# A change to a kernel

A Trainium2 kernel in raw Bass. Each change is traced through the code before it is run; then its result is given, and at the end why.

## The inputs

From the reference program:

~~~python
kernel_name = 'mk_gnn_resnorm_d1_gnn_r8_41c574'
_drawn_inputs = setup_inputs
def setup_inputs(seed: int=0):
    np.random.seed(seed)
    _w = jnp.asarray
    def _rec_inputs():
        import jax
        import jax.numpy as jnp
        _gk = jax.random.key(seed)
        x = -0.0003713 + 1 * jax.random.normal(jax.random.fold_in(_gk, 1), (6250, 128), jnp.float32)
        _s = jax.random.randint(jax.random.fold_in(_gk, 2), (50000,), 0, 6250, jnp.int32)
        _d = jax.random.randint(jax.random.fold_in(_gk, 3), (50000,), 0, 6250, jnp.int32)
        _loop = jnp.arange(6250, dtype=jnp.int32)
        src = jnp.concatenate([_s, _d, _loop])
        dst = jnp.concatenate([_d, _s, _loop])
        _o = jnp.argsort(dst, stable=True)
        src = src[_o]
        dst = dst[_o]
        edge_attr_128 = 9.41057e-06 + 1 * jax.random.normal(jax.random.fold_in(_gk, 12), (106250, 128), jnp.float32)
        return (x, src, dst, edge_attr_128)
    x, src, dst, edge_attr_128 = _rec_inputs()
    def _L0_gnn_setup():
        import jax, jax.numpy as jnp
        import numpy as np
        N_NODES = 12500
        N_EDGES = 200000
        D_NODE = 128
        D_EDGE = 128
        D_GLOB = 16
        D_HID = 256
        N_GRAPHS = 64
        key = jax.random.key(seed)
        ks = jax.random.split(key, 8)
        x = jax.random.normal(ks[0], (N_NODES, D_NODE), dtype=jnp.float32)
        edge_index = jax.random.randint(ks[1], (2, N_EDGES), 0, N_NODES, dtype=jnp.int64)
        edge_attr = jax.random.normal(ks[2], (N_EDGES, D_EDGE), dtype=jnp.float32)
        u = jax.random.normal(ks[3], (N_GRAPHS, D_GLOB), dtype=jnp.float32)
        batch = jnp.sort(jax.random.randint(ks[4], (N_NODES,), 0, N_GRAPHS, dtype=jnp.int64))
        d_in = D_NODE + D_EDGE + D_GLOB
        W1 = jax.random.normal(ks[5], (d_in, D_HID), dtype=jnp.float32) / np.sqrt(d_in)
        b1 = jnp.zeros((D_HID,), dtype=jnp.float32)
        W2 = jax.random.normal(ks[6], (D_HID, D_NODE), dtype=jnp.float32) / np.sqrt(D_HID)
        b2 = jnp.zeros((D_NODE,), dtype=jnp.float32)
        return {'x': x, 'edge_index': edge_index, 'edge_attr': edge_attr, 'u': u, 'batch': batch, 'W1': W1, 'b1': b1, 'W2': W2, 'b2': b2}
    _L0_gnn_all = _L0_gnn_setup()
    _L0_gnn_in = {k: v for k, v in _L0_gnn_all.items() if k in ('u', 'W1', 'b1', 'W2', 'b2')}
    del _L0_gnn_all
    return {'x': x, 'src': src, 'dst': dst, 'edge_attr_128': edge_attr_128, 'L0_gnn_u': _L0_gnn_in['u'], 'L0_gnn_W1': _L0_gnn_in['W1'], 'L0_gnn_b1': _L0_gnn_in['b1'], 'L0_gnn_W2': _L0_gnn_in['W2'], 'L0_gnn_b2': _L0_gnn_in['b2']}
def setup_inputs(seed=0):
    import zlib
    import numpy as np
    out = dict(_drawn_inputs(seed))
    spreads = {'L0_gnn_b1': (0.0, 0.31), 'L0_gnn_b2': (0.0, 0.1)}
    factors = {}
    for name, (base, spread) in spreads.items():
        noise = np.random.default_rng([zlib.crc32(name.encode()), seed]).standard_normal(out[name].shape)
        drawn = base * np.exp(spread * noise) if base else spread * noise
        out[name] = jnp.asarray(drawn.astype(out[name].dtype))
    for name, factor in factors.items():
        out[name] = (out[name] * factor).astype(out[name].dtype)
    return out
~~~

## The kernel

This version passes the check below. Parts that the changes do not touch are left out, as marked.

~~~python
from contextlib import ExitStack
import concourse.bass as bass
from concourse import mybir
ALU = mybir.AluOpType
ACT = mybir.ActivationFunctionType
AX_X = mybir.AxisListType.X
F32 = mybir.dt.float32
I32 = mybir.dt.int32
P = 128
WIN = 32
R = 3
C = 4
ROWS = 128
TILES = C * R
SPAN = P
EDGES_WIN = R * ROWS
EDGES_GRP = C * EDGES_WIN
# ... lines 18 to 24 stand in the diff
J = BLOCK // P
EPS = 1e-5
# ... lines 27 to 35 stand in the diff
    n_edges = edges.shape[0]
    d_glob = u.shape[1]
    hid = w1.shape[1]
    m_chunks = hid // P
    assert d == P and hid % P == 0 and w1.shape[0] == 2 * d + d_glob
# ... lines 41 to 50 left out
    n_big = 10
    late0 = n_big * BLOCK
    half = BLOCK // 2
# ... lines 54 to 57 left out
    pieces = [(b * BLOCK, P, J) for b in range(n_big)]
    pieces += [(late0 + h * half, P, J // 2) for h in range(3)]
    pieces += [(odd0, odd_nodes, 1), (n_nodes - 2 * P, P, 1), (n_nodes - P, P, 1)]
    n_pieces = len(pieces)
    A, B, C_, ODD, E, END = range(n_big, n_pieces)
    LAST = n_big - 1
    x_slot = [sum(p[2] for p in pieces[:n]) for n in range(n_pieces)]
    x_slots = sum(p[2] for p in pieces)
    complete_at = COMPLETE_AT + [n_grp]
    assert len(complete_at) == n_pieces
# ... lines 68 to 105 stand in the diff
    gen_blocks = agg_cols // BLOCK
    gen_x = n_nodes // P
    gen_odd = n_nodes - gen_x * P
    gen_cut = gen_odd // 16 * 16
    with ExitStack() as ctx:
        def sb(name, shape, dt=F32):
            return ctx.enter_context(nc.sbuf_tensor(name, shape, dt))
        def psum(name, shape):
            return ctx.enter_context(nc.psum_tensor(name, shape, F32))
# ... lines 115 to 118 left out
        sums = sb("sums", [P, 2, PAIR, d])
# ... lines 120 to 143 left out
        w1_x = sb("w1_x", [P, hid])
# ... lines 145 to 147 left out
        b1_col = sb("b1_col", [P, m_chunks])
        bias = sb("bias", [P, m_chunks])
        w2_sb = sb("w2_sb", [P, m_chunks, d])
        b2_rows = sb("b2_rows", [P, d])
        half_b2 = sb("half_b2", [P, d])
# ... lines 153 to 159 stand in the diff
        stats = sb("stats", [P, x_slots, 6])
        mean_var = sb("mean_var", [P, x_slots, 2])
        eps_col = sb("eps_col", [P, 1])
        std = sb("std", [P, x_slots])
        rstd = sb("rstd", [P, x_slots])
# ... lines 165 to 172 stand in the diff
        def rows(n, buffer):
            _, p, j = pieces[n]
            return buffer[0:p, x_slot[n]:x_slot[n] + j]
        def hidden_bank(n, m):
# ... lines 177 to 183 stand in the diff
        def part_cols(k):
            return slice(late_cols(late_parts[k][0]).start, late_cols(late_parts[k][-1]).stop)
        def hidden_out(n, m):
            _, p, j = pieces[n]
# ... lines 188 to 194 stand in the diff
        weights_landed = sem("weights_landed")
        edges_landed = [sem(f"edges_landed{i}") for i in range(SLOTS)]
        x_landed = [sem(f"x_landed{k}") for k in range(len(turns))]
# ... lines 198 to 211 left out
        batch_copied = sem("batch_copied")
        batch_turned = sem("batch_turned")
        group_added = sem("group_added")
# ... lines 215 to 218 left out
        rel_cols_ready = sem("rel_cols_ready")
        place_ready = sem("place_ready")
        x_turned = sem("x_turned")
        x_t_ready = sem("x_t_ready")
        late_x_summed = sem("late_x_summed")
        late_x_kept = sem("late_x_kept")
        late_added = sem("late_added")
        hidden_summed = sem("hidden_summed")
        hidden_ready = sem("hidden_ready")
        out_summed = sem("out_summed")
        xb_ready = sem("xb_ready")
        y_ready = sem("y_ready")
        stats_ready = sem("stats_ready")
        moments_ready = sem("moments_ready")
        std_ready = sem("std_ready")
        rstd_ready = sem("rstd_ready")
        normalized = sem("normalized")
        late_normalized = sem("late_normalized")
# ... lines 237 to 242 left out
        gen_added = sem("gen_added")
# ... lines 244 to 270 left out
        def _(sp):
            dst_full = dst[0:full_grp * EDGES_GRP].rearrange("(g c e) -> g c e", c=C, e=EDGES_WIN)
            sp.dma_start(dst_rows[0:pad0], dst_full[0:pad0]).then_inc(dst_landed, 16)
            def load_group(g):
                slot = g % SLOTS
# ... lines 276 to 282 left out
                at = g * EDGES_GRP
# ... lines 284 to 288 left out
                src = edges[at:at + rest_rows * R, :].rearrange("(p r) f -> p (r f)", r=R)
                t = rest_wins * R
                to = edge_ring[0:rest_rows, slot, t:t + R].rearrange("p r f -> p (r f)")
                cut = rest_rows // 16 * 16
                sp.dma_start(to[0:cut], src[0:cut]).then_inc(edges_landed[slot], 16)
                sp.dma_start(to[cut:rest_rows], src[cut:rest_rows]).then_inc(edges_landed[slot], 16)
                sp.dma_start(edge_ring[rest_rows:rest_rows + 1, slot, t:t + rest_tiles],
                             edges[n_edges - rest_tiles:n_edges, :].rearrange("(o r) f -> o r f", o=1)
                             ).then_inc(edges_landed[slot], 16)
# ... lines 298 to 302 left out
            def load_x_late(k):
                n = A + k
                landed = x_landed[n_big + min(k // 2, 2)]
                if n == ODD:
                    for r0, r1 in ((0, odd_cut), (odd_cut, odd_nodes)):
                        sp.dma_start(x_all[r0:r1, x_slot[n]], x[odd0 + r0:odd0 + r1, :]).then_inc(landed, 16)
                    return
                node0, p, j = pieces[n]
                sp.dma_start(rows(n, x_all).rearrange("p j f -> p (j f)"),
                             x[node0:node0 + p * j, :].rearrange("(p j) f -> p (j f)", j=j)).then_inc(landed, 16)
# ... lines 313 to 317 left out
            for g in range(1, n_grp):
# ... lines 319 to 326 stand in the diff
                src = x_all[0:p, x_slot[n0]:x_slot[n0] + (n1 - n0) * j].rearrange("p (n j) f -> p n (j f)", j=j)
                to = out[node0:node0 + nodes, :].rearrange("(n p j) f -> p n (j f)", p=p, j=j)
                cut = p if p == P else odd_cut
                sp.dma_start(to[0:cut], src[0:cut]).then_inc(stored, 16)
                if cut < p:
                    sp.dma_start(to[cut:p], src[cut:p]).then_inc(stored, 16)
            def wait_scaled(n):
                if n in pool_scaled:
                    sp.wait_ge(late_normalized, n - pool_scaled.start + 1)
                else:
                    sp.wait_ge(normalized, sum(m not in pool_scaled for m in range(n + 1)))
            wait_scaled(LAST - 1)
# ... lines 339 to 344 left out
            with sp.If(general > 0):
                sp.wait_ge(stored, 16 * n_stores)
                sp.sem_inc(gen_start, 1)
                step = GEN_TILES * P
                flat = edge_ring[:].rearrange("p s r f -> p (s r) f")
                at = gen_steps * step
                sp.dma_start(flat[0:gen_rest, GEN_TILES], edges[at:n_edges, :]).then_inc(gen_landed, 16)
                sp.dma_start(gen_dst[0:gen_rest, GEN_TILES:GEN_TILES + 1],
                             dst[at:n_edges].rearrange("(e o) -> e o", o=1)).then_inc(gen_landed, 16)
                with sp.Fori(0, gen_steps) as s:
                    sp.wait_ge(gen_tile_used, gen_blocks * (1 + GEN_TILES * s))
# ... lines 356 to 377 left out
        def _(pool):
# ... lines 379 to 397 left out
            def add_half_b2(k):
                pool.wait_ge(x_turned, k + 1)
                for n in turns[k][1]:
                    _, p, j = pieces[n]
                    xn = rows(n, x_all)
                    nc.gpsimd.tensor_tensor(xn, xn, half_b2[0:p].unsqueeze(1).broadcast_to([p, j, d]),
                                            ALU.add).then_inc(xb_ready, 1)
            def scale_rows(n):
                _, p, j = pieces[n]
                pool.wait_ge(rstd_ready, n + 1)
                for slot in range(x_slot[n], x_slot[n] + j):
# ... lines 409 to 415 stand in the diff
                for n in pool_scaled:
                    if scale_step[n] == b:
                        scale_rows(n)
        @block.scalar
        def _(act):
            nc.scalar.preload_act_table(ACT.Sqrt)
            loads = [
                (w1_x[:], w1[0:d, :]),
# ... lines 424 to 434 left out
            for to, src in loads:
                act.dma_start(to, src, allow_slow_non_contiguous=True).then_inc(weights_landed, 16)
            lt = local_t[:].rearrange("p (g t) -> p t g", t=TILES)
            t0 = 0
            for n, ps in enumerate(turned_to):
                act.wait_ge(local_turned, n + 1)
                t1 = min(t0 + per_bank, TILES)
                last = nc.scalar.copy(lt[0:ROWS, t0:t1],
                                      ps[0:ROWS, 0:(t1 - t0) * n_grp].rearrange("p (t g) -> p t g", g=n_grp))
                t0 = t1
            last.then_inc(local_t_ready, 1)
            def copy_batch(b):
                k = len(groups(b))
                act.wait_ge(group_summed, batch_first[b + 1])
# ... lines 449 to 455 stand in the diff
                act.wait_ge(x_turned, k + 1)
                if 2 <= part[0] < n_big:
                    act.wait_ge(hidden_summed, m_chunks * (part[0] - 1))
                at = 0
                for n in part:
                    _, p, j = pieces[n]
                    to = x_t[:, n % 2] if n < n_big else x_t_late[:, late_cols(n)]
                    last = nc.scalar.copy(to.rearrange("f (p j) -> f j p", j=j),
# ... lines 464 to 486 stand in the diff
            def root(n):
                _, p, _ = pieces[n]
# ... lines 489 to 497 stand in the diff
                if b == 1:
                    act.wait_ge(bias_summed, 1)
                    for m in range(m_chunks):
                        last = nc.scalar.activation(bias[:, m:m + 1], out_ps[:, m:m + 1], ACT.Identity,
# ... lines 502 to 522 stand in the diff
                act.wait_ge(gen_start, 1)
                def gen_piece(n, p):
                    act.wait_ge(gen_x_turned, n + 1)
                    nc.scalar.copy(x_t[:, 0, 0:p], xt_ps[:, 0:p]).then_inc(gen_x_t_ready, 1)
                    for m in range(m_chunks):
                        act.wait_ge(gen_hidden_summed, m_chunks * n + m + 1)
                        nc.scalar.activation(hid_t[:, 0, m, 0:p], hid_ps[m][:, 0:p], ACT.Relu,
# ... lines 530 to 537 left out
        def _(dve):
# ... lines 539 to 544 left out
            for n, (g, least) in enumerate(least_at):
                last = nc.vector.tensor_scalar(late_base[:, n:n + 1], row_no[:], g - 0.5, float(least),
                                               ALU.is_gt, ALU.mult)
            last.then_inc(pad_set, 1)
# ... lines 549 to 569 left out
            def make_onehot(b):
                g, k = batch_first[b], len(groups(b))
                if b >= BUFFERS:
                    dve.wait_ge(group_summed, batch_first[b - BUFFERS + 1])
                loc = local_t[0:ROWS, g * TILES:(g + k) * TILES].unsqueeze(2).broadcast_to([ROWS, k * TILES, WIN])
                cols = iota[0:ROWS, 0:WIN].unsqueeze(1).broadcast_to([ROWS, k * TILES, WIN])
                nc.vector.tensor_tensor(onehot[0:ROWS, b % BUFFERS, 0:k * TILES], cols, loc,
                                        ALU.is_equal).then_inc(onehot_ready, 1)
            def make_place(b):
                g, k = batch_first[b], len(groups(b))
                if b >= BUFFERS:
                    dve.wait_ge(batch_turned, b - BUFFERS + 1)
                if k == 1:
                    nc.vector.tensor_scalar(place[:, b % BUFFERS, 0], iota[:, 0:SPAN], rel_cols[:, g:g + 1], None,
                                            ALU.is_equal).then_inc(place_ready, 1)
                else:
                    cols = iota[:, 0:SPAN].unsqueeze(1).broadcast_to([P, k, SPAN])
                    at = rel_cols[:, g:g + k].unsqueeze(2).broadcast_to([P, k, SPAN])
                    nc.vector.tensor_tensor(place[:, b % BUFFERS, 0:k], cols, at, ALU.is_equal).then_inc(place_ready, 1)
            loaded = {}
            def load_bases(k):
                n = min(IT, n_grp - k * IT)
                _, vals = nc.values_load_multi_w_load_instructions(
                    bases[0:1, k * BASE_PITCH:k * BASE_PITCH + n], engines=[mybir.EngineType.DVE],
                    min_val=0, max_val=n_nodes - 1,
                    skip_runtime_bounds_check_because="bases were clamped to the nodes on the chip")
                return vals
            def add_batch(b):
                for i, g in enumerate(groups(b)):
                    if g % IT == 0:
                        loaded["bases"] = load_bases(g // IT)
                    if i == 0:
                        dve.wait_ge(batch_turned, b + 1)
# ... lines 603 to 609 stand in the diff
                y_n, stats_n, moments_n = rows(n, x_all), rows(n, stats), rows(n, mean_var)
                std_n, rstd_n = rows(n, std), rows(n, rstd)
                if step == 0:
                    dve.wait_ge(out_summed, n + 1)
                    dve.wait_ge(xb_ready, x_order.index(n) + 1)
                    y_flat = y_n.rearrange("p j f -> p (j f)")
                    nc.vector.scalar_tensor_tensor(
                        out=y_flat, in0=y_flat, scalar=2.0, in1=out_bank(n)[0:p, 0:j * d],
                        op0=ALU.mult, op1=ALU.add).then_inc(y_ready, 1)
                elif step == 1:
                    dve.wait_ge(y_ready, n + 1)
                    for jj in range(j):
                        last = nc.vector.bn_stats(stats_n[:, jj], y_n[:, jj])
                    last.then_inc(stats_ready, 1)
                elif step == 2:
                    dve.wait_ge(stats_ready, n + 1)
                    for jj in range(j):
                        last = nc.vector.bn_aggr(moments_n[:, jj], stats_n[:, jj])
                    last.then_inc(moments_ready, 1)
                elif step == 3:
                    dve.wait_ge(std_ready, n + 1)
                    nc.vector.reciprocal(rstd_n, std_n).then_inc(rstd_ready, 1)
                elif step == 4:
                    dve.wait_ge(rstd_ready, n + 1)
                    for jj in range(j):
                        last = nc.vector.tensor_scalar(y_n[:, jj], y_n[:, jj], moments_n[:, jj, 0:1],
                                                       rstd_n[:, jj:jj + 1], ALU.subtract, ALU.mult)
                    last.then_inc(normalized, 1)
# ... lines 638 to 653 stand in the diff
                elif step == 1:
                    nc.vector.tensor_reduce(extreme[0:n_grp, 1], local_rows[0:n_grp], AX_X, ALU.min).then_inc(prep, 1)
                elif step == 2:
# ... lines 657 to 669 left out
                elif step == 3:
                    dve.wait_ge(worst_turned, 1)
                    nc.vector.tensor_reduce(worst_row[0:1], out_ps[0:1, worst_at], AX_X,
                                            ALU.max).then_inc(prep, 1)
                    dve.wait_ge(prep, PREP_WORST_ROW)
# ... lines 675 to 717 stand in the diff
                nc.vector.memset(agg_t[:], 0.0).then_inc(gen_zeroed, 1)
                dve.wait_ge(gen_zeroed, 1)
                def gen_match(tiles, tile_rows, t0, rel_count, tiles_before, adds_before):
                    for t in range(tiles):
                        dve.wait_ge(gen_tile_used, tiles_before + t - 1)
                        nc.vector.tensor_scalar(gen_onehot[0:tile_rows, t % 2], iota[0:tile_rows],
# ... lines 724 to 726 left out
                    nc.vector.tensor_scalar(gen_rel[0:tile_rows, t0:t0 + tiles], gen_rel[0:tile_rows, t0:t0 + tiles],
                                            -float(BLOCK), None, ALU.add).then_inc(gen_rel_ready, 1)
                    dve.wait_ge(gen_rel_ready, rel_count)
# ... lines 730 to 736 stand in the diff
                dve.wait_ge(gen_rel_ready, 1)
                for nb in range(gen_blocks):
                    nc.vector.tensor_scalar(gen_onehot[0:gen_rest, 0], iota[0:gen_rest],
                                            gen_rel[0:gen_rest, GEN_TILES:], None,
                                            ALU.is_equal).then_inc(gen_onehot_ready, 1)
                    dve.wait_ge(gen_tile_used, nb + 1)
                    nc.vector.tensor_scalar(gen_rel[0:gen_rest, GEN_TILES:], gen_rel[0:gen_rest, GEN_TILES:],
                                            -float(BLOCK), None, ALU.add).then_inc(gen_rel_ready, 1)
# ... lines 745 to 747 left out
                with dve.Fori(0, gen_steps) as s:
                    dve.wait_ge(gen_landed, 32 * s + 64)
                    nc.vector.tensor_copy(gen_rel[:, 0:GEN_TILES], gen_dst[:, 0:GEN_TILES]).then_inc(gen_rel_ready, 1)
# ... lines 751 to 755 left out
                def gen_piece(n, p, loads):
# ... lines 757 to 759 left out
                    nc.vector.tensor_tensor(y_n, y_n, half_b2[0:p], ALU.add).then_inc(gen_xb_ready, 1)
                    dve.wait_ge(gen_xb_ready, n + 1)
                    dve.wait_ge(gen_out_summed, n + 1)
                    nc.vector.scalar_tensor_tensor(out=y_n, in0=y_n, scalar=2.0, in1=out_ps[0:p, 0:d],
                                                   op0=ALU.mult, op1=ALU.add).then_inc(gen_y_ready, 1)
# ... lines 765 to 778 left out
        def _(pe):
            pe.wait_ge(consts_ready, 4)
            pe.wait_ge(rel_ready, 1)
            nc.tensor.transpose(out_ps[0:C, rel_at], rel[0:n_grp, :], ident[0:n_grp, 0:n_grp]).then_inc(rel_turned, 1)
            pe.wait_ge(rel_t_ready, 1)
            nc.tensor.matmul(out_ps[:, spread_at], to_window[:], rel_t[:, 0:n_grp], start=True,
                             stop=True).then_inc(rel_spread, 1)
            pe.wait_ge(prep, PREP_LOCAL)
            for t in range(TILES):
                c, r = divmod(t, R)
                ps, col = turned_to[t // per_bank], t % per_bank
                last = nc.tensor.transpose(ps[0:ROWS, col * n_grp:(col + 1) * n_grp], local_rows[0:n_grp, c, r::R],
                                           ident[0:n_grp, 0:n_grp])
# ... lines 792 to 798 stand in the diff
                        whole = g < full_grp or c < rest_wins
                        p = ROWS if whole else rest_rows + (r < rest_tiles)
                        last = nc.tensor.matmul(bank[c * WIN:(c + 1) * WIN],
                                                onehot[0:p, b % BUFFERS, i * TILES + c * R + r],
                                                edge_ring[0:p, slot, c * R + r],
                                                start=(r == 0), stop=(r == R - 1))
# ... lines 805 to 822 stand in the diff
                part = turns[k][1]
                if part[0] < n_big:
                    pe.wait_ge(x_landed[part[0]], 16)
                else:
                    of = late_parts.index(part)
                    pe.wait_ge(x_landed[n_big + of], 48 if ODD in part else 32)
                if k > 0:
                    pe.wait_ge(x_t_ready, k)
                at = 0
                for n in part:
                    _, p, j = pieces[n]
                    for jj in range(j):
# ... lines 835 to 883 stand in the diff
                                                hidden_out(n, m)[:, jj * p:(jj + 1) * p],
# ... lines 885 to 902 stand in the diff
                                                start=True, stop=True)
                    last.then_inc(bias_summed, 1)
                if b == WORST_STEP:
                    pe.wait_ge(worst_ready, 1)
# ... lines 907 to 926 stand in the diff
                pe.wait_ge(gen_start, 1)
                flat = edge_ring[:].rearrange("p s r f -> p (s r) f")
# ... lines 929 to 931 left out
                for nb in range(nbs):
# ... lines 933 to 939 stand in the diff
                        n = nbs * s + nb
                        pe.wait_ge(gen_landed, 32 * s + 64)
# ... lines 942 to 948 stand in the diff
                    pe.wait_ge(gen_x_landed, 16 * n + 16 * loads)
                    nc.tensor.transpose(xt_ps[:, 0:p], x_all[0:p, 0], ident[0:p, 0:p]).then_inc(gen_x_turned, 1)
                    pe.wait_ge(gen_x_t_ready, n + 1)
                    for m in range(m_chunks):
                        nc.tensor.matmul(hid_ps[m][:, 0:p], w1_x[:, m * P:(m + 1) * P], x_t[:, 0, 0:p],
                                         start=True, stop=False)
                        nc.tensor.matmul(hid_ps[m][:, 0:p], w1_a[:, m * P:(m + 1) * P], agg_t[:, bass.ds(n * P, p)],
                                         start=False, stop=True).then_inc(gen_hidden_summed, 1)
                    pe.wait_ge(gen_hidden_ready, m_chunks * n + m_chunks)
                    for m in range(m_chunks):
                        last = nc.tensor.matmul(out_ps[0:p, 0:d], hid_t[:, 0, m, 0:p], w2_sb[:, m],
                                                start=(m == 0), stop=(m == m_chunks - 1))
                    last.then_inc(gen_out_summed, 1)
# ... lines 962 to 965 left out
def kernel(**inputs):
# ... lines 967 to 972 left out
    for name in _INS:
        a = _np.ascontiguousarray(inputs[name])
        arrays[f"in_{name}_dram"] = a
        args.append(nc.dram_tensor(f"in_{name}_dram", a.shape, _mybir.dt.from_np(a.dtype), kind="ExternalInput").ap())
    shape = _np.shape(inputs["x"])
    args.append(nc.dram_tensor("out_0_dram", shape, _mybir.dt.float32, kind="ExternalOutput").ap())
# ... lines 979 to 981 left out
~~~

## The check

Each version is built for the chip and then run in the instruction-level simulator with its race detector on. The run must end, and the outputs must be finite and agree with the reference within bounds. A version can fail by a data race, a semaphore race, a deadlock, NaN or inf, wrong values, a read of memory that it has not written, or a refusal by the build. The simulator fills memory that was never written with NaN and refuses most reads of bytes that still belong to an earlier tile. The race detector takes semaphore waits and drains, with what follows from them, as order. Queue order serves between TensorE's matmuls and transposes, except in the row-tile case below; on another engine it does not order a compute instruction's write after an earlier compute instruction's read, whatever the distance. It also counts as data races, when nothing orders them, two engines on one PSUM bank and 32-partition quadrant, reads included; two matmuls from different row tiles of one tiling mode into one bank and quadrant; and two Pool instructions in which different Q7 cores both read or both write the same 16 partitions, the cores being counted from each operand's start partition. A wait on an engine's compute instruction covers its earlier compute instructions. Most reads of SBUF or PSUM bytes last written under another tensor's name are refused, padding included.

## Change 1, to the kernel above

~~~diff
--- before.py
+++ after.py
@@ -18,7 +18,7 @@
 SLOTS = 12
 PAIR = 2
 BUFFERS = 5
-AHEAD = 4
+AHEAD = 5
 IT = 6
 BASE_PITCH = 8
 BLOCK = 512
@@ -27,9 +27,9 @@
 GEN_TILES = 10
 COMPLETE_AT = [6, 12, 18, 24, 30, 36, 40, 46, 52, 58, 60, 64, 66, 67, 68]
 SINGLE0 = 66
-OUT_LATER = 2
-FIRST_MID = 9
-END_FIRST = 1
+LATE_LOAD_AT = [2, 3, 4, 5, 7, 8]
+LATE_TURN_STEP = [3, 5, 6]
+LATE_SUM_STEP = [5, 6, 7]
 def gnn_resnorm_kernel(nc: bass.Bass, x: bass.AP, dst: bass.AP, edges: bass.AP, u: bass.AP,
                        w1: bass.AP, b1: bass.AP, w2: bass.AP, b2: bass.AP, out: bass.AP):
     n_nodes, d = x.shape
@@ -68,38 +68,25 @@
     least_at = [(complete_at[n], pieces[n + 1][0]) for n in range(n_pieces - 1)]
     batch_first = list(range(0, SINGLE0, PAIR)) + list(range(SINGLE0, n_grp)) + [n_grp]
     n_batch = len(batch_first) - 1
-    mid = range(FIRST_MID, END)
     def groups(b):
         return range(batch_first[b], batch_first[b + 1])
-    hidden_step = []
-    for n in range(n_pieces):
-        at_least = hidden_step[-1] + (1 if n < ODD else 0) if n > LAST else 0
-        hidden_step.append(max(batch_first.index(complete_at[n]) + (n in mid), at_least))
-    out_step = [b + 1 for b in hidden_step[:n_big]]
-    for n in range(A, n_pieces):
-        out_step.append(min(hidden_step[n] + OUT_LATER, n_batch + 1))
-    n_steps = n_batch + 2
-    relu_step = [h + (A <= n < E and n not in mid) for n, h in enumerate(hidden_step)]
-    moments_step = [o + (n >= A) + (o + (n >= A) == n_batch - 1) for n, o in enumerate(out_step)]
+    hidden_step = [batch_first.index(c) for c in complete_at]
+    out_step = [min(h + 1, n_batch) for h in hidden_step]
+    y_step = out_step
+    moments_step = [o + (n < LAST) for n, o in enumerate(out_step)]
     root_step = [m + 1 for m in moments_step]
-    scale_step = [m + 1 + (n >= LAST) for n, m in enumerate(moments_step)]
+    scale_step = root_step
     pool_scaled = range(LAST, E)
-    assert all(a <= b for a, b in zip(out_step, out_step[1:])) and hidden_step[END] == n_batch
-    assert all(h < o for h, o in zip(hidden_step, out_step))
+    assert all(a < b for a, b in zip(hidden_step, hidden_step[1:])) and hidden_step[END] == n_batch
     made_by = [min(b + 3 + sum(hidden_step[n] <= b for n in range(AHEAD - 2)), n_batch) for b in range(n_batch)]
-    light_step = [h + 2 for h, g in zip(hidden_step, hidden_step[1:n_big]) if g > h + 2]
     late_parts = [(A, B), (C_, ODD), (E, END)]
-    late_load_at = [2, 3, 4, 5, 7, 8]
-    late_turn_step = light_step[0:3]
-    late_chunks = [(k, m) for k in range(2) for m in range(m_chunks)]
-    late_chunk_step = light_step[1:5]
     turns = sorted([(1 if n == 0 else out_step[n - 1], (n,)) for n in range(n_big)]
-                   + list(zip(late_turn_step, late_parts)))
+                   + list(zip(LATE_TURN_STEP, late_parts)))
     x_order = [n for _, part in turns for n in part]
     turned_at = {part[0]: k for k, (_, part) in enumerate(turns)}
     x_load_at = {1: 0} | {complete_at[n - 1]: n for n in range(1, n_big)}
-    hidden_x_step = [h - (n >= E or n in mid) for n, h in enumerate(hidden_step)]
-    assert len(late_chunk_step) == len(late_chunks) and late_chunk_step[-1] < hidden_step[A]
+    hidden_x_step = [max(h - 1, turns[turned_at[n]][0] + 1) for n, h in enumerate(hidden_step[:n_big])]
+    last_x_step = hidden_x_step[LAST]
     gen_steps = n_edges // (GEN_TILES * P)
     gen_rest = n_edges - gen_steps * GEN_TILES * P
     assert 0 < gen_rest <= P and GEN_TILES < 2 * TILES
@@ -153,7 +140,7 @@
         x_all = sb("x_all", [P, x_slots, d])
         x_t = sb("x_t", [P, 2, BLOCK])
         x_t_late = sb("x_t_late", [P, n_nodes - late0])
-        x_hid_late = sb("x_hid_late", [P, m_chunks, pieces[E][0] - late0])
+        x_hid_late = sb("x_hid_late", [P, m_chunks, 2 * half])
         hid_t = sb("hid_t", [P, 2, m_chunks, BLOCK])
         hid_t_late = local_rows[:].rearrange("p c e -> p (c e)")[:, 0:3 * m_chunks * half].rearrange(
             "p (n m h) -> p n m h", n=3, m=m_chunks)
@@ -165,8 +152,9 @@
         gen_dst = sb("gen_dst", [P, GEN_TILES + 1], I32)
         gen_rel = sb("gen_rel", [P, GEN_TILES + 1])
         gen_onehot = edge_ring[:, 2, 0:2 * J].rearrange("p (h t) f -> p h (t f)", h=2)
-        sum_ps = [psum(f"sum_ps{i}", [P, BLOCK]) for i in range(2)]
-        turn_ps = [psum(f"turn_ps{i}", [P, BLOCK]) for i in range(2)]
+        sum_ps = psum("sum_ps", [P, BLOCK])
+        turn_ps = psum("turn_ps", [P, BLOCK])
+        keep_ps = [psum(f"keep_ps{m}", [P, BLOCK]) for m in range(m_chunks)]
         xt_ps = psum("xt_ps", [P, BLOCK])
         hid_ps = [psum(f"hid_ps{m}", [P, BLOCK]) for m in range(m_chunks)]
         out_ps = psum("out_ps", [P, BLOCK])
@@ -177,7 +165,9 @@
             _, p, j = pieces[n]
             if n < n_big:
                 return hid_ps[m][:]
-            return hid_ps[n % 2][:, m * half:m * half + p * j]
+            bank, at = {A: (hid_ps[0], 0), B: (hid_ps[1], 0), C_: (keep_ps[0], 0), ODD: (xt_ps, 0),
+                        E: (keep_ps[1], 0), END: ((xt_ps, 2 * P), (keep_ps[1], P))[m]}[n]
+            return bank[:, at + m * p * j:at + (m + 1) * p * j]
         def late_cols(n):
             node0, p, j = pieces[n]
             return slice(node0 - late0, node0 - late0 + p * j)
@@ -188,7 +178,7 @@
             to = hid_t[:, n % 2, m] if n < n_big else hid_t_late[:, (n - n_big) % 3, m, 0:p * j]
             return to
         def out_bank(n):
-            return xt_ps if n >= n_big and n % 2 == 0 else out_ps
+            return {B: hid_ps[0], ODD: hid_ps[0], E: hid_ps[1]}.get(n, out_ps)
         pad_set = sem("pad_set")
         dst_landed = sem("dst_landed")
         bases_landed = sem("bases_landed")
@@ -319,8 +309,8 @@
                 load_group(g)
                 if g in x_load_at:
                     load_x(x_load_at[g])
-                if g in late_load_at:
-                    load_x_late(late_load_at.index(g))
+                if g in LATE_LOAD_AT:
+                    load_x_late(LATE_LOAD_AT.index(g))
             def store(n0, n1):
                 node0, p, j = pieces[n0]
                 nodes = sum(pieces[n][1] * pieces[n][2] for n in range(n0, n1))
@@ -409,7 +399,7 @@
                     last = nc.gpsimd.tensor_scalar(x_all[0:p, slot], x_all[0:p, slot], mean_var[0:p, slot, 0:1],
                                                    rstd[0:p, slot:slot + 1], ALU.subtract, ALU.mult)
                 last.then_inc(late_normalized, 1)
-            for b in range(scale_step[END]):
+            for b in range(scale_step[END] + 1):
                 for k, (turn_step, _) in enumerate(turns):
                     if turn_step == b:
                         add_half_b2(k)
@@ -449,7 +439,7 @@
                 if b >= 2:
                     act.wait_ge(batch_turned, b - 1)
                 w = C * WIN if b < n_batch - 1 else last_wins * WIN
-                nc.scalar.copy(sums[0:w, b % 2, 0:k], sum_ps[b % 2][0:w, 0:k * d].rearrange("s (k f) -> s k f", k=k)
+                nc.scalar.copy(sums[0:w, b % 2, 0:k], sum_ps[0:w, 0:k * d].rearrange("s (k f) -> s k f", k=k)
                                ).then_inc(batch_copied, 1)
             def copy_x_t(k):
                 part = turns[k][1]
@@ -464,23 +454,21 @@
                                           xt_ps[:, at:at + p * j].rearrange("f (j p) -> f j p", j=j))
                     at += p * j
                 last.then_inc(x_t_ready, 1)
-            def keep_chunk(i):
-                k, m = late_chunks[i]
-                act.wait_ge(late_x_summed, i + 1)
-                cols = part_cols(k)
-                nc.scalar.copy(x_hid_late[:, m, cols], out_ps[:, 0:cols.stop - cols.start]).then_inc(late_x_kept, 1)
+            def keep_chunk(m):
+                act.wait_ge(late_x_summed, m + 1)
+                nc.scalar.copy(x_hid_late[:, m], keep_ps[m][:, 0:2 * half]).then_inc(late_x_kept, 1)
             def relu(n):
                 _, p, j = pieces[n]
                 for m in range(m_chunks):
-                    if n < n_big:
+                    if n < n_big or n == END:
                         act.wait_ge(hidden_summed, m_chunks * n + m + 1)
-                    elif n < E:
-                        act.wait_ge(late_added, m_chunks * (n - n_big) + m + 1)
+                    elif n <= B:
+                        act.wait_ge(late_added, m_chunks * (n - A) + m + 1)
                     else:
                         act.wait_ge(hidden_summed, m_chunks * (n + 1))
                     if m == 0 and (2 <= n < n_big or n >= n_big + 3):
                         act.wait_ge(out_summed, n - 1 if n < n_big else n - 2)
-                    src = x_hid_late[:, m, late_cols(n)] if n_big <= n < E else hidden_bank(n, m)
+                    src = x_hid_late[:, m, late_cols(n)] if A <= n <= B else hidden_bank(n, m)
                     nc.scalar.activation(hidden_out(n, m).rearrange("h (j p) -> h j p", j=j),
                                          src.rearrange("h (p j) -> h j p", j=j), ACT.Relu,
                                          bias=bias[:, m:m + 1]).then_inc(hidden_ready, 1)
@@ -489,9 +477,8 @@
                 act.wait_ge(moments_ready, n + 1)
                 nc.scalar.activation(rows(n, std), rows(n, mean_var)[:, :, 1], ACT.Sqrt,
                                      bias=eps_col[0:p]).then_inc(std_ready, 1)
-            for b in range(n_steps):
-                if b < n_batch:
-                    copy_batch(b)
+            for b in range(n_batch):
+                copy_batch(b)
                 if b == 0:
                     act.wait_ge(weights_landed, 16 * n_weights)
                     nc.scalar.mul(half_b2[:], b2_rows[:], 0.5).then_inc(half_b2_ready, 1)
@@ -502,21 +489,24 @@
                                                     bias=b1_col[:, m:m + 1])
                     last.then_inc(bias_ready, 1)
                     act.wait_ge(bias_ready, 1)
-                for n in range(n_pieces):
-                    if relu_step[n] == b:
-                        relu(n)
-                for n in range(n_pieces):
+                for n in range(LAST):
                     if root_step[n] == b:
                         root(n)
-                for i, chunk_step in enumerate(late_chunk_step):
-                    if chunk_step == b:
-                        keep_chunk(i)
+                for n in range(n_pieces):
+                    if hidden_step[n] == b:
+                        relu(n)
+                for n in range(LAST, E):
+                    if root_step[n] == b:
+                        root(n)
+                if LATE_SUM_STEP[0] == b:
+                    for m in range(m_chunks):
+                        keep_chunk(m)
                 for k, (turn_step, _) in enumerate(turns):
                     if turn_step == b:
                         copy_x_t(k)
-            for n in range(n_pieces):
-                if root_step[n] >= n_steps:
-                    root(n)
+            relu(END)
+            root(E)
+            root(END)
             act.wait_ge(flag_ready, 1)
             general = act.value_load(flag[0:1, 0:1], min_val=0, max_val=1)
             with act.If(general > 0):
@@ -603,7 +593,7 @@
                     if g > 0:
                         dve.wait_ge(group_added, g)
                     to = agg_t[:, bass.ds(loaded["bases"][g % IT], SPAN)]
-                    nc.vector.tensor_tensor(to, to, turn_ps[b % 2][:, i * SPAN:(i + 1) * SPAN],
+                    nc.vector.tensor_tensor(to, to, turn_ps[:, i * SPAN:(i + 1) * SPAN],
                                             ALU.add).then_inc(group_added, 1)
             def norm_step(n, step):
                 _, p, j = pieces[n]
@@ -638,16 +628,10 @@
             def add_x_hidden(n):
                 dve.wait_ge(hidden_summed, m_chunks * (n + 1))
                 if n == A:
-                    dve.wait_ge(late_x_kept, len(late_chunks))
+                    dve.wait_ge(late_x_kept, m_chunks)
                 for m in range(m_chunks):
                     xh = x_hid_late[:, m, late_cols(n)]
                     nc.vector.tensor_tensor(xh, hidden_bank(n, m), xh, ALU.add).then_inc(late_added, 1)
-            def moments(n):
-                for step in range(3):
-                    norm_step(n, step)
-            def normalize(n):
-                for step in (3, 4):
-                    norm_step(n, step)
             def check(step):
                 if step == 0:
                     nc.vector.tensor_reduce(extreme[0:n_grp, 0], local_rows[0:n_grp], AX_X, ALU.max)
@@ -675,43 +659,38 @@
                     nc.vector.tensor_scalar(flag[0:1], worst_row[0:1], 0.0, None, ALU.is_gt).then_inc(flag_ready, 1)
             dve.wait_ge(local_t_ready, 1)
             make_onehot(0)
-            make_onehot(1)
             dve.wait_ge(rel_cols_ready, 1)
             make_place(0)
+            make_onehot(1)
             dve.wait_ge(agg_zeroed, 1)
-            def scale(n):
-                norm_step(n, 3)
-                if n not in pool_scaled:
-                    norm_step(n, 4)
-            for b in range(n_steps):
+            for b in range(n_batch):
                 if b == WORST_STEP + 1:
                     check(3)
-                if 0 < b <= n_batch:
-                    add_batch(b - 1)
-                for n in range(A, E):
-                    if relu_step[n] == b:
+                for n in (A, B):
+                    if hidden_step[n] == b:
                         add_x_hidden(n)
-                if b < n_batch:
-                    for m in range(made_by[b - 1] if b > 0 else 2, made_by[b]):
-                        make_onehot(m)
-                        make_place(m - 1)
-                    if b == n_batch - AHEAD - 1:
-                        make_place(n_batch - 1)
+                add_batch(b)
+                for m in range(made_by[b - 1] if b > 0 else 2, made_by[b]):
+                    make_onehot(m)
+                    make_place(m - 1)
+                if b == n_batch - AHEAD - 1:
+                    make_place(n_batch - 1)
                 if CHECK0 <= b < CHECK0 + 3:
                     check(b - CHECK0)
-                for n in range(E):
+                for n in range(END):
+                    if y_step[n] == b:
+                        norm_step(n, 0)
                     if moments_step[n] == b:
-                        moments(n)
+                        norm_step(n, 1)
+                        norm_step(n, 2)
                     if scale_step[n] == b:
-                        scale(n)
-            for n in range(E):
-                if moments_step[n] >= n_steps:
-                    moments(n)
-                if scale_step[n] >= n_steps:
-                    scale(n)
-            for n_step in range(5):
-                norm_step(E, n_step)
-                norm_step(END, n_step)
+                        norm_step(n, 3)
+                        if n not in pool_scaled:
+                            norm_step(n, 4)
+            norm_step(E, 3)
+            norm_step(E, 4)
+            for step in range(5):
+                norm_step(END, step)
             general = dve.value_load(flag[0:1, 0:1], min_val=0, max_val=1)
             with dve.If(general > 0):
                 dve.wait_ge(gen_start, 1)
@@ -730,7 +709,7 @@
                     dve.wait_ge(gen_added, adds_before)
                 def gen_add(nb):
                     at = agg_t[:, bass.ds(nb * BLOCK, BLOCK)]
-                    nc.vector.tensor_tensor(at, at, sum_ps[0][:, :], ALU.add).then_inc(gen_added, 1)
+                    nc.vector.tensor_tensor(at, at, sum_ps[:, :], ALU.add).then_inc(gen_added, 1)
                 dve.wait_ge(gen_landed, 32)
                 nc.vector.tensor_copy(gen_rel[0:gen_rest, GEN_TILES:], gen_dst[0:gen_rest, GEN_TILES:]
                                       ).then_inc(gen_rel_ready, 1)
@@ -792,7 +771,7 @@
                 if col == per_bank - 1 or t == TILES - 1:
                     last.then_inc(local_turned, 1)
             def sum_group(b, i, g):
-                slot, bank = g % SLOTS, sum_ps[b % 2][:, i * d:(i + 1) * d]
+                slot, bank = g % SLOTS, sum_ps[:, i * d:(i + 1) * d]
                 pe.wait_ge(edges_landed[slot], 16 * (g // SLOTS + (1 if g < full_grp else rest_wins + 3)))
                 for r in range(R):
                     for c in range(C if g < full_grp else last_wins):
@@ -805,18 +784,16 @@
                 last.then_inc(group_summed, 1)
             def sum_batch(b):
                 pe.wait_ge(onehot_ready, b + 1)
-                if b >= 2:
-                    pe.wait_ge(batch_copied, b - 1)
                 for i, g in enumerate(groups(b)):
                     sum_group(b, i, g)
             def turn_batch(b):
                 pe.wait_ge(batch_copied, b + 1)
                 pe.wait_ge(place_ready, b + 1)
-                if b >= 2:
-                    pe.wait_ge(group_added, batch_first[b - 1])
+                if b > 0:
+                    pe.wait_ge(group_added, batch_first[b])
                 w = C * WIN if b < n_batch - 1 else last_wins * WIN
                 for i in range(len(groups(b))):
-                    last = nc.tensor.matmul(turn_ps[b % 2][:, i * SPAN:(i + 1) * SPAN], sums[0:w, b % 2, i],
+                    last = nc.tensor.matmul(turn_ps[:, i * SPAN:(i + 1) * SPAN], sums[0:w, b % 2, i],
                                             place[0:w, b % BUFFERS, i], start=True, stop=True)
                 last.then_inc(batch_turned, 1)
             def turn_x(k):
@@ -835,49 +812,42 @@
                         last = nc.tensor.transpose(xt_ps[:, at:at + p], x_all[0:p, x_slot[n] + jj], ident[0:p, 0:p])
                         at += p
                 last.then_inc(x_turned, 1)
-            def sum_x_chunk(i):
-                k, m = late_chunks[i]
-                pe.wait_ge(x_t_ready, turned_at[late_parts[k][0]] + 1)
-                pe.wait_ge(y_ready, sum(b < late_chunk_step[i] for b in out_step))
-                cols = part_cols(k)
-                nc.tensor.matmul(out_ps[:, 0:cols.stop - cols.start], w1_x[:, m * P:(m + 1) * P], x_t_late[:, cols],
-                                 start=True, stop=True).then_inc(late_x_summed, 1)
+            def sum_x_kept():
+                pe.wait_ge(x_t_ready, turned_at[A] + 1)
+                for m in range(m_chunks):
+                    nc.tensor.matmul(keep_ps[m][:, 0:2 * half], w1_x[:, m * P:(m + 1) * P], x_t_late[:, part_cols(0)],
+                                     start=True, stop=True).then_inc(late_x_summed, 1)
+            def sum_x_late(n, m, clear):
+                nc.tensor.matmul(hidden_bank(n, m), w1_x[:, m * P:(m + 1) * P], x_t_late[:, late_cols(n)],
+                                 start=clear, stop=False, skip_group_check=True)
             def sum_hidden_x(n):
-                late = n >= n_big
-                if not late:
-                    pe.wait_ge(x_t_ready, turned_at[n] + 1)
-                    if n > 0:
-                        pe.wait_ge(hidden_ready, m_chunks * n)
-                else:
-                    pe.wait_ge(x_t_ready, len(turns))
-                    pe.wait_ge(late_added, m_chunks * (n - 1 - n_big))
+                pe.wait_ge(x_t_ready, turned_at[n] + 1)
+                if n > 0:
+                    pe.wait_ge(hidden_ready, m_chunks * n)
                 for m in range(m_chunks):
-                    nc.tensor.matmul(hidden_bank(n, m), w1_x[:, m * P:(m + 1) * P],
-                                     x_t_late[:, late_cols(n)] if late else x_t[:, n % 2],
-                                     start=(m == 0 or not late), stop=False, skip_group_check=late)
+                    nc.tensor.matmul(hidden_bank(n, m), w1_x[:, m * P:(m + 1) * P], x_t[:, n % 2],
+                                     start=True, stop=False)
             def sum_hidden_a(n):
                 node0, p, j = pieces[n]
                 pe.wait_ge(group_added, complete_at[n])
-                alone = n_big <= n < E
-                if alone:
+                if A <= n <= B:
                     pe.wait_ge(hidden_ready, m_chunks * n_big)
-                    if n > B:
-                        pe.wait_ge(late_added, m_chunks * (n - 1 - n_big))
                 for m in range(m_chunks):
+                    if n == END:
+                        pe.wait_ge(hidden_ready, m_chunks * (ODD + m + 1))
                     nc.tensor.matmul(hidden_bank(n, m), w1_a[:, m * P:(m + 1) * P], agg_t[:, node0:node0 + p * j],
-                                     start=alone, stop=True, skip_group_check=n >= E).then_inc(hidden_summed, 1)
+                                     start=A <= n <= B, stop=True, skip_group_check=n > B).then_inc(hidden_summed, 1)
             def sum_out(n):
                 _, p, j = pieces[n]
-                pe.wait_ge(hidden_ready, m_chunks * (n + 1))
-                if n == A:
-                    pe.wait_ge(x_t_ready, len(turns))
-                elif n > 0:
-                    pe.wait_ge(y_ready, n if n < A else n - 1)
-                kept = sum(b < out_step[n] for b in late_chunk_step)
-                if n < n_big and kept:
-                    pe.wait_ge(late_x_kept, kept)
+                if 0 < n <= A:
+                    pe.wait_ge(y_ready, n)
+                elif n in (B, E):
+                    pe.wait_ge(late_added, m_chunks * (1 if n == B else 2))
+                elif n > A:
+                    pe.wait_ge(y_ready, {C_: A, ODD: B, END: C_}[n] + 1)
                 if n == 1:
                     pe.wait_ge(flag_ready, 1)
+                pe.wait_ge(hidden_ready, m_chunks * (n + 1))
                 for jj in range(j):
                     for m in range(m_chunks):
                         last = nc.tensor.matmul(out_bank(n)[0:p, jj * d:(jj + 1) * d],
@@ -885,18 +855,21 @@
                                                 w2_sb[:, m], start=(m == 0), stop=(m == m_chunks - 1))
                 last.then_inc(out_summed, 1)
             pe.wait_ge(local_t_ready, 1)
-            for b in range(n_steps):
-                if b < n_batch:
-                    sum_batch(b)
-                for n in mid:
+            for b in range(n_batch):
+                sum_batch(b)
+                for n in range(n_pieces):
+                    if n < n_big and hidden_x_step[n] == b:
+                        sum_hidden_x(n)
                     if hidden_step[n] == b:
                         sum_hidden_a(n)
-                if 0 < b <= n_batch:
-                    turn_batch(b - 1)
-                if END_FIRST and hidden_step[END] == b:
-                    sum_hidden_a(END)
+                for n in range(END):
+                    if out_step[n] == b and n not in range(B, E):
+                        sum_out(n)
+                turn_batch(b)
+                for n in range(B, E):
+                    if out_step[n] == b:
+                        sum_out(n)
                 if b == 1:
-                    pe.wait_ge(rel_cols_ready, 1)
                     pe.wait_ge(weights_landed, 16 * n_weights)
                     for m in range(m_chunks):
                         last = nc.tensor.matmul(out_ps[:, m:m + 1], w1_u[:, m * P:(m + 1) * P], u_col[:],
@@ -907,20 +880,29 @@
                     pe.wait_ge(y_ready, 1)
                     nc.tensor.transpose(out_ps[0:1, worst_at], worst[0:n_grp, 0:1],
                                         ident[0:n_grp, 0:n_grp]).then_inc(worst_turned, 1)
-                for n in range(n_pieces):
-                    if out_step[n] == b:
-                        sum_out(n)
-                for i, chunk_step in enumerate(late_chunk_step):
-                    if chunk_step == b:
-                        sum_x_chunk(i)
                 for k, (turn_step, _) in enumerate(turns):
                     if turn_step == b:
                         turn_x(k)
-                for n in range(n_pieces):
-                    if hidden_x_step[n] == b and not n_big <= n < E:
-                        sum_hidden_x(n)
-                    if hidden_step[n] == b and n not in mid and not (END_FIRST and n == END):
-                        sum_hidden_a(n)
+                if LATE_SUM_STEP[0] == b:
+                    sum_x_kept()
+                if LATE_SUM_STEP[1] == b:
+                    pe.wait_ge(x_t_ready, turned_at[C_] + 1)
+                    pe.wait_ge(late_x_kept, 1)
+                    for m in range(m_chunks):
+                        sum_x_late(C_, m, m == 0)
+                if LATE_SUM_STEP[2] == b:
+                    pe.wait_ge(x_t_ready, turned_at[E] + 1)
+                    pe.wait_ge(late_x_kept, 2)
+                    sum_x_late(E, 0, True)
+                    sum_x_late(E, 1, False)
+                    sum_x_late(END, 1, False)
+                if b == last_x_step:
+                    pe.wait_ge(x_t_ready, len(turns))
+                    sum_x_late(ODD, 0, True)
+                    sum_x_late(ODD, 1, False)
+                    sum_x_late(END, 0, False)
+            sum_hidden_a(END)
+            sum_out(END)
             pe.wait_ge(flag_ready, 1)
             general = pe.value_load(flag[0:1, 0:1], min_val=0, max_val=1)
             with pe.If(general > 0):
@@ -933,7 +915,7 @@
                     pe.wait_ge(gen_onehot_ready, nb + 1)
                     if nb > 0:
                         pe.wait_ge(gen_added, nb)
-                    nc.tensor.matmul(sum_ps[0][:, :], flat[0:gen_rest, GEN_TILES], gen_onehot[0:gen_rest, 0],
+                    nc.tensor.matmul(sum_ps[:, :], flat[0:gen_rest, GEN_TILES], gen_onehot[0:gen_rest, 0],
                                      start=True, stop=True).then_inc(gen_tile_used, 1)
                 with pe.Fori(0, gen_steps) as s:
                     with pe.Fori(0, nbs) as nb:
@@ -942,7 +924,7 @@
                         pe.wait_ge(gen_added, nbs + n)
                         for t in range(GEN_TILES):
                             pe.wait_ge(gen_onehot_ready, nbs + GEN_TILES * n + (t + 1))
-                            nc.tensor.matmul(sum_ps[0][:, :], flat[:, t], gen_onehot[:, t % 2],
+                            nc.tensor.matmul(sum_ps[:, :], flat[:, t], gen_onehot[:, t % 2],
                                              start=(t == 0), stop=(t == GEN_TILES - 1)).then_inc(gen_tile_used, 1)
                 pe.wait_ge(gen_added, nbs * (1 + gen_steps))
                 def gen_piece(n, p, loads):
~~~

### Trace

**Step 1. Hunks in order.**
- AHEAD goes 4 to 5; the LATE_* step lists replace OUT_LATER, FIRST_MID and END_FIRST.
- The schedule lists are rewritten; `x_hid_late` shrinks to 512 columns per chunk.
- PSUM: `sum_ps` and `turn_ps` become single banks, and `keep_ps` x2 is new.
- `hidden_bank` and `out_bank` are remapped for pieces 10 to 15.
- SP: list names only. Pool: one more loop trip.
- ACT: `copy_batch`, `keep_chunk`, `relu`, order of roots, tail.
- DVE: `add_batch(b)` instead of `b-1`, norm steps split, tail.
- PE: batch waits, kept sums, hidden and output sums, loop order.
- General path: `sum_ps[0]` becomes `sum_ps`.

**Step 2. Numbers.** 106250 edges in groups of 1536 give 69 full groups and one partial one, so n_grp = 70. Batches 0 to 32 hold pairs and 33 to 36 single groups: n_batch = 37. A=10, B=11, C_=12, ODD=13 (5888 to 5994, 106 nodes), E=14, END=15.
- hidden_step: 3,6,9,12,15,18,20,23,26,29,30,32,33,34,35,37, strictly increasing, so the assert holds.
- out_step: 4,7,10,13,16,19,21,24,27,30,31,33,34,35,36,37.
- moments_step for 9 to 14: 30,31,33,34,35,36; root and scale come one step later.
- turns: k0 piece 0 at 1, k1 (A,B) at 3, k2 piece 1 at 4, k3 (C_,ODD) at 5, k4 (E,END) at 6, k5 piece 2 at 7, up to k12 piece 9 at 27.
- hidden_x_step: 2,5,8,11,14,17,20,22,25,28.

**Step 3. PSUM space.** sum, turn, keep x2, xt, hid x2 and out make eight banks of 512 fp32. That is exactly the eight the Trainium skill's PSUM page gives.

**Step 4. Is single `sum_ps` overwritten before ACT copies it?** The `batch_copied, b - 1` wait is gone from `sum_batch`. But `turn_batch(b)` runs in the same PE trip and has `pe.wait_ge(batch_copied, b + 1)`, so `sum_batch(b+1)` follows the copy. For `turn_ps`, trip 1 waits group_added 2, trip 36 waits 69: every add of the previous batch. `sums[b % 2]` keeps its `batch_turned, b - 1`. Both single banks are ordered.

**Step 5. AHEAD = 5 with BUFFERS = 5.** For b from 9 to 31 made_by is b+6, so trip b makes onehot b+5, waiting for batch b to be summed. PE sums it at the start of trip b, with no need of this onehot. `make_place(b+4)` needs batch b-1 turned. At b = 31 `make_place(36)` waits batch_turned 32, which `add_batch(31)` has already waited for. No cycle arises here.

**Step 6. Late x sums: `keep_ps`.** At trip 5 PE fills both banks after x_t_ready 2; ACT copies 512 columns of each into `x_hid_late[:, m]`. At trip 6 C_ writes `keep_ps[0]` after late_x_kept 1; at trip 7 E and END chunk 1 write `keep_ps[1]` after 2. C_ chunk 0 has start=True, chunk 1 False: the PSUM page says the first clears the whole bank's bits, so the second overwrites its disjoint columns 256:512. `keep_ps[1]` holds 0:128, 128:256 and END at 256:384, one clear. The later `w1_a` matmuls have start=False and add. No later start touches these banks.

**Step 7. Does `xt_ps` collide with transposes?** The last turn is at trip 27; at trip 28 `pe.wait_ge(x_t_ready, len(turns))` waits all 13 copies. ODD takes 0:106 and 106:212, END chunk 0 takes 256:384, again one clear. ACT reads ODD before END is added: `hidden_ready, m_chunks * (ODD + m + 1)` is 28 for chunk 0 (ODD's relu done) and 30 for chunk 1 (E's relu has left `keep_ps[1]`). relu(END) reads chunk 0 at hidden_summed 31 while PE may write the other bank. The two engines are on different banks.

**Step 8. A and B in `hid_ps`.** Both A chunks lie in `hid_ps[0]`, both B chunks in `hid_ps[1]`, each a complete start/stop matmul. `hidden_ready` 20 puts them after relu(9). The second start clears bits, not data. DVE waits for both chunks (22, 24), and late_x_kept 2 covers the copied halves. relu reads `x_hid_late` after late_added 1 to 4.

**Step 9. Output banks.**
- out_ps for A waits y_ready 10, C_ waits 11 (A read), END waits 13 (C_ read).
- `hid_ps[0]` for B waits late_added 2; ODD waits y_ready 12 (B read).
- `hid_ps[1]` for E waits late_added 4.

y_ready rises in piece order, so each count names the right reader. For `hid_t_late`, ODD's relu waits out_summed 11 (A), E's 12 (B), END's 13 (C_): slots 0, 1, 2.

**Step 10. Cycles between trips?** Trip 30: PE needs group_added 60 (DVE trip 29) and hidden_ready 20 (ACT trip 29). DVE's `add_x_hidden(A)` comes before `add_batch(30)` but of trip 30's work needs only PE's hidden sum, issued before `turn_batch(30)`. Trip 34: DVE scale(B) needs root(B), which ACT runs after relu(ODD), which needs group_added 67 from DVE trip 33. Trip 35: E needs group_added 68, added in DVE trip 34 before its scale. Tail: END needs 70 from `add_batch(36)`; ACT does relu(END), then root(E), which DVE's `norm_step(E, 3)` awaits. The chain advances.

**Step 11. The check steps.** CHECK0 and WORST_STEP stand in unseen lines. `sum_out(1)` at trip 7 now precedes the worst transpose of that trip and needs flag_ready; WORST_STEP = 7 would hang. In the earlier version DVE trip 7 ran moments(1), needing that same output before trip 8's check(3), so 7 would have hung there too. The passing version hence bounds it at 6, and check(3) then comes at the head of DVE trip 7 or sooner, ahead of `add_batch(7)`.

**Step 12. The removed rel_cols_ready wait before the bias sum.** `turn_batch(0)` in trip 0 waits place_ready 1, and DVE makes place 0 after `dve.wait_ge(rel_cols_ready, 1)`. The order follows by transitivity.

**Step 13. Hidden x for big pieces.** Piece 6 has x and a both in trip 20, x first; its turn is at 19. The `x_t` copy for piece n waits hidden_summed 2(n-1), covering the sums of n-2. `hidden_ready` 2n frees `hid_ps`. These hold from 0 to 9.

**Step 14. Late loads and Pool.** E and END are loaded after groups 7 and 8, before the ring of 12 wraps, and turned at trip 6. Pool's half-bias follows `turns`, and DVE indexes `x_order` to match. Pool scales 9 to 13 on rstd_ready 10 to 14, raised in piece order. `normalized` rises for 0 to 8, E, END, as the stores count.

**Step 15. Weighing.** `turned_to` and the bases wait stand in unseen lines, and nothing printed contradicts them. No unordered pair, cycle or lost partial sum was found. The riskiest new access is END's partial sum in `xt_ps` and `keep_ps[1]` beside ODD and E, closed by `pe.wait_ge(hidden_ready, m_chunks * (ODD + m + 1))`. The forecast is that the version passes.

Verdict before the run: it passes the check (chance of passing: 88 in 100).

### Result

The version passed the check.

## Why change 1 passed

A near version failed with a data race:

~~~text
RaceCondition: Single-core race (core 0)
WRITE(rstd) without proper synchronization with prior op READ(rstd) which is Pool instruction #41, but this WRITE is only synchronized with Pool instructions through #30.
[cut]
~~~

From that version to this one (the hunks that bear on the fault; 6 others are left out):

~~~diff
--- before.py
+++ after.py
@@ -679,5 +678,5 @@
                 if CHECK0 <= b < CHECK0 + 3:
                     check(b - CHECK0)
-                for n in range(E):
+                for n in range(END):
                     if y_step[n] == b:
                         norm_step(n, 0)
@@ -689,12 +688,8 @@
                         if n not in pool_scaled:
                             norm_step(n, 4)
-            for n in (E, END):
-                for step in range(3):
-                    norm_step(n, step)
-                if n == E:
-                    norm_step(ODD, 3)
-            for n in (E, END):
-                norm_step(n, 3)
-                norm_step(n, 4)
+            norm_step(E, 3)
+            norm_step(E, 4)
+            for step in range(5):
+                norm_step(END, step)
             general = dve.value_load(flag[0:1, 0:1], min_val=0, max_val=1)
             with dve.If(general > 0):
~~~

The place where the near version broke is the end of the normalization, where DVE writes `rstd` and Pool reads it for `pool_scaled`, pieces 9 to 13. `scale_step` for ODD is 36, the last trip of DVE's loop, so `norm_step(n, 3)` writes ODD's `rstd` there and raises `rstd_ready` to 14. Pool's `pool.wait_ge(rstd_ready, n + 1)` then lets its reads start.

The near version had the same write in its loop, because `for n in range(E):` includes ODD, and then a second `norm_step(ODD, 3)` in its tail. That reciprocal rewrites bytes Pool may be reading, and step 3 waits only for `std_ready`, never for Pool. This fits "WRITE(rstd) without proper synchronization with prior op READ(rstd)", the read being Pool instruction #41. The message names no piece, but its counts point to ODD: Pool scales pieces 9 to 13 in 4 + 2 + 2 + 2 + 1 = 11 instructions, ODD's is the last, and #41 lies 11 past #30. The printed DVE lines also write every other piece's `rstd` only once.

Here the loop runs over `range(END)` and the tail holds steps 3 and 4 of E and all five of END, so no piece gets a second reciprocal. The deciding rule is the check's: a write after another engine's read needs a wait that covers that read.

In the kernel before the change, `scale(n)` ran once for each piece before E through complementary step tests, and the tail ran the five steps of E and END once each. No run of this version on a chip is shown.

The trace in hindsight. The forecast was right. Step 14 comes nearest to the deciding point: Pool reads on `rstd_ready` 10 to 14, in piece order. It does not ask whether any `rstd` is written again after Pool's read, which is what the near version got wrong.

Step 1 is false in "one more loop trip": the bound expression gains one, but `scale_step[END]` falls from 41 to 38, so Pool's trips go from 41 to 39. Its line on the banks is too wide: A and B keep their `hid_ps` columns in `hidden_bank`, and END keeps `out_ps` in `out_bank`.

The other schedule and semaphore numbers recount correctly. Step 11 rested on the unseen `WORST_STEP`; its argument from the old `moments(1)` at trip 7 holds, and the pass agrees with it. The unseen lines named in step 15 raised no failure in this run.

To carry over. When per-piece steps move between a scheduled loop and a hand-written tail, list which trip or tail line runs each step for each piece, and check that a buffer read by another engine is not written a second time without a wait that covers that read.
